# A change to a kernel

A Trainium2 kernel in Tile. Each change is traced through the code before it is run; then its result is given, and at the end why.

## The inputs

The reference program's inputs, by name, type and shape:

~~~text
x: float32 [32, 512, 128]
adj: float32 [512, 512]
L0_gnn_a: float32 [256, 1]
L1_gnn_Wp: float32 [128, 128]
L1_gnn_bp: float32 [128]
L1_gnn_a_src: float32 [128]
L1_gnn_a_dst: float32 [128]
L1_gnn_gat_g: float32 [128]
L1_gnn_gat_b: float32 [128]
L1_gnn_eps: float32 [1]
L1_gnn_W1: float32 [128, 128]
L1_gnn_b1: float32 [128]
L1_gnn_mlp_g: float32 [128]
L1_gnn_mlp_b: float32 [128]
L1_gnn_W2: float32 [128, 128]
L1_gnn_b2: float32 [128]
L2_gnn_W: float32 [2, 128, 128]
L2_gnn_e: float32 [1, 256]
L2_gnn_bias: float32 [128]
L3_gnn_W: float32 [128, 128]
L3_gnn_a_src: float32 [128, 1]
L3_gnn_a_dst: float32 [128, 1]
~~~

## The kernel

This version passes the check below.

~~~python
from contextlib import ExitStack
import concourse.bass as bass
import concourse.tile as tile
from concourse import mybir
from concourse.masks import make_identity
from concourse._compat import with_exitstack
F32 = mybir.dt.float32
AF = mybir.ActivationFunctionType
ALU = mybir.AluOpType
P = 128
LEAKY = 0.2
LN_EPS = 1e-5
L0_EPS = 1e-14
FILL = -3.0e38
LOWEST = -3.4e38
L2_NEG = 9.0e15
@with_exitstack
def tile_gnn_stack(
    ctx: ExitStack,
    tc: tile.TileContext,
    x,
    adj,
    l0_a,
    l1_wp,
    l1_bp,
    l1_a_src,
    l1_a_dst,
    l1_gat_g,
    l1_gat_b,
    l1_eps,
    l1_w1,
    l1_b1,
    l1_mlp_g,
    l1_mlp_b,
    l1_w2,
    l1_b2,
    l2_w,
    l2_e,
    l2_bias,
    l3_w,
    l3_a_src,
    l3_a_dst,
    out,
):
    nc = tc.nc
    B, N, D = x.shape
    NB = N // P
    ME = l2_e.shape[1]
    NK = ME // P
    PSUM = bass.MemoryType.PSUM
    cst = ctx.enter_context(tc.tile_pool(name="cst", bufs=1))
    pre = ctx.enter_context(tc.tile_pool(name="pre", bufs=1))
    big = ctx.enter_context(tc.tile_pool(name="big", bufs=5))
    wk = ctx.enter_context(tc.tile_pool(name="wk", bufs=2))
    sm = ctx.enter_context(tc.tile_pool(name="sm", bufs=3))
    ps = ctx.enter_context(tc.tile_pool(name="ps", bufs=2, space=PSUM))
    def const(shape, name):
        return cst.tile(shape, F32, tag=name, name=name)
    def bank(tag, bufs=2):
        return ps.tile([P, 512], F32, tag=tag, name=f"ps_{tag}", bufs=bufs)
    def blk(c):
        return slice(c * P, (c + 1) * P)
    def blocks(t):
        return t.rearrange("p (c d) -> p c d", c=NB)
    def chunk(tag):
        return big.tile([P, N], F32, tag=tag, name=tag)
    adj_n = [chunk("e1") for c in range(NB)]
    for c in range(NB):
        (nc.sync, nc.scalar)[c % 2].dma_start(adj_n[c], adj[blk(c), :])
    def load_x(b):
        t = wk.tile([P, NB, D], F32, tag="x0", name="x0", bufs=3)
        nc.sync.dma_start(t, x[b].rearrange("(c p) d -> p c d", p=P))
        return t
    def column(src, name):
        t = const([P, 1], name)
        nc.gpsimd.dma_start(t, src)
        return t
    def as_column(v):
        return v.rearrange("(p o) -> p o", o=1)
    def row_bc(v, name):
        t = const([P, D], name)
        nc.gpsimd.dma_start(t, v.partition_broadcast(P))
        return t
    def matrix(src, name):
        t = const([P, D], name)
        nc.sync.dma_start(t, src)
        return t
    a_i = column(l0_a[0:P, :], "a_i")
    a_j = column(l0_a[P : 2 * P, :], "a_j")
    ident = const([P, P], "ident")
    make_identity(nc, ident)
    ones = const([P, P], "ones")
    nc.gpsimd.memset(ones, 1.0)
    nhalf = const([P, NB], "nhalf")
    nc.gpsimd.memset(nhalf, -0.5)
    phalf = const([P, 1], "phalf")
    nc.gpsimd.memset(phalf, 0.5)
    def replicated(col, name):
        t = const([P, P], name)
        nc.vector.tensor_scalar(t, ones, col, None, ALU.mult)
        return t
    a_i_rep = replicated(a_i, "a_i_rep")
    a_j_rep = replicated(a_j, "a_j_rep")
    adj_t = const([P, NB, N], "adj_t")
    for j in range(NB):
        pt = bank("tr")
        for c in range(NB):
            nc.tensor.transpose(pt[:, blk(c)], adj_n[c][:, blk(j)], ident)
        nc.vector.tensor_copy(adj_t[:, j, :], pt)
    C = {}
    def prepare_l1():
        wp = matrix(l1_wp, "wp")
        w1 = matrix(l1_w1, "w1")
        w2 = matrix(l1_w2, "w2")
        bp_col = column(as_column(l1_bp), "bp_col")
        asrc = column(as_column(l1_a_src), "l1_asrc")
        adst = column(as_column(l1_a_dst), "l1_adst")
        eps = column(l1_eps.partition_broadcast(P), "l1_eps")
        C["mlp_g"] = column(as_column(l1_mlp_g), "mlp_g")
        C["mlp_b"] = column(as_column(l1_mlp_b), "mlp_b")
        for k, v in (("bp", l1_bp), ("gat_g", l1_gat_g), ("gat_b", l1_gat_b), ("b1", l1_b1), ("b2", l1_b2)):
            C[k] = row_bc(v, k + "_bc")
        C["wp"], C["w1"], C["w2"] = wp, w1, w2
        vecs = score_vectors(wp, asrc, adst, "l1")
        C["l1_ws"], C["l1_wd_rep"] = vecs
        both = const([P, 1], "l1_both")
        nc.vector.tensor_tensor(both, asrc, adst, ALU.add)
        bp_rep = replicated(bp_col, "bp_rep")
        pc = bank("sm", 1)
        nc.tensor.matmul(pc[:, 0:1], bp_rep, both, start=True, stop=True)
        C["l1_sbias"] = const([P, 1], "l1_sbias")
        nc.vector.tensor_copy(C["l1_sbias"], pc[:, 0:1])
        eps1 = const([P, 1], "eps1")
        nc.vector.tensor_scalar(eps1, eps, 1.0, None, ALU.add)
        a1t = const([P, NB, N], "a1t")
        nc.gpsimd.tensor_copy(a1t, adj_t)
        for c in range(NB):
            nc.vector.scalar_tensor_tensor(
                a1t[:, c, blk(c)], ident, eps1, adj_t[:, c, blk(c)], ALU.mult, ALU.add
            )
        C["a1t"] = a1t
        mask1 = const([P, NB, N], "mask1")
        for c in range(NB):
            nc.vector.tensor_scalar(mask1[:, c, :], adj_n[c], 0.0, FILL, ALU.is_le, ALU.mult)
        C["mask1"] = mask1
    def score_vectors(w, asrc, adst, name):
        pt = bank("tr")
        nc.tensor.transpose(pt[:, 0:P], w, ident)
        wt = const([P, P], name + "_wt")
        nc.vector.tensor_copy(wt, pt[:, 0:P])
        pv = bank("sm", 1)
        nc.tensor.matmul(pv[:, 0:1], wt, asrc, start=True, stop=True)
        nc.tensor.matmul(pv[:, 1:2], wt, adst, start=True, stop=True)
        v = const([P, 2], name + "_wsd")
        nc.vector.tensor_copy(v, pv[:, 0:2])
        return v[:, 0:1], replicated(v[:, 1:2], name + "_wd_rep")
    def prepare_l3():
        w3 = matrix(l3_w, "w3")
        asrc = column(l3_a_src, "l3_asrc")
        adst = column(l3_a_dst, "l3_adst")
        C["w3"] = w3
        C["l3_ws"], C["l3_wd_rep"] = score_vectors(w3, asrc, adst, "l3")
        mask3 = const([P, NB, N], "mask3")
        nc.gpsimd.tensor_copy(mask3, C["mask1"])
        for c in range(NB):
            own = pre.tile([P, P], F32, tag="own", name="own")
            nc.vector.tensor_tensor(own, adj_n[c][:, blk(c)], ident, ALU.add)
            nc.vector.tensor_scalar(mask3[:, c, blk(c)], own, 0.0, FILL, ALU.is_le, ALU.mult)
        C["mask3"] = mask3
    def prepare_l2():
        C["w2_0"] = matrix(l2_w[0], "l2_w0")
        C["w2_1"] = matrix(l2_w[1], "l2_w1")
        C["l2_bias"] = row_bc(l2_bias, "l2_bias_bc")
        e_cols = const([P, NK], "e_cols")
        nc.gpsimd.dma_start(e_cols, l2_e.rearrange("o (c p) -> p (o c)", p=P))
        e_last = const([P, 1], "e_last")
        nc.gpsimd.dma_start(e_last, l2_e[0, ME - 1 : ME].partition_broadcast(P))
        kiota = const([P, ME], "kiota")
        nc.gpsimd.iota(kiota, [[1, ME]], 0, 0, allow_small_or_imprecise_dtypes=True)
        kcol = const([P, NK], "kcol")
        nc.gpsimd.iota(kcol, [[P, NK]], 1, 1, allow_small_or_imprecise_dtypes=True)
        before = const([P, P], "before")
        nc.gpsimd.affine_select(
            out=before, in_=ones, compare_op=ALU.is_gt, fill=0.0, base=0,
            pattern=[[1, P]], channel_multiplier=-1,
        )
        m = [chunk("nm3") for c in range(NB)]
        q = [chunk("e3") for c in range(NB)]
        for c in range(NB):
            nc.vector.tensor_scalar(m[c], adj_n[c], 0.0, None, ALU.is_gt)
            nc.vector.tensor_tensor_scan(q[c], m[c], m[c], 0.0, ALU.add, ALU.max)
        yield
        po = bank("sm", 1)
        for c in range(NB):
            nc.tensor.matmul(po[:, c : c + 1], before, q[c][:, N - 1 : N], start=True, stop=c == 0)
            for d in range(c):
                nc.tensor.matmul(po[:, c : c + 1], ones, q[d][:, N - 1 : N], start=False, stop=d == c - 1)
        off = const([P, NB], "off")
        nc.vector.tensor_copy(off, po[:, 0:NB])
        end = const([P, NB], "end")
        for c in range(NB):
            nc.vector.tensor_tensor(end[:, c : c + 1], off[:, c : c + 1], q[c][:, N - 1 : N], ALU.add)
        rows = [pre.tile([P, ME], F32, tag=f"rows{c}", name=f"rows{c}") for c in range(NB)]
        for c in range(NB):
            upto = pre.tile([P, ME], F32, tag="upto", name="upto")
            nc.vector.tensor_scalar(upto, kiota, end[:, c : c + 1], None, ALU.is_lt)
            nc.vector.scalar_tensor_tensor(rows[c], kiota, off[:, c : c + 1], upto, ALU.is_ge, ALU.mult)
        rows_t = []
        for kc in range(NK):
            pt = bank("tr")
            for c in range(NB):
                nc.tensor.transpose(pt[:, blk(c)], rows[c][:, blk(kc)], ident)
            t = chunk("nm1")
            nc.vector.tensor_copy(t, pt)
            rows_t.append(t)
        yield
        for c in range(NB):
            nc.vector.tensor_scalar(q[c], q[c], off[:, c : c + 1], float(2 * ME), ALU.add, ALU.min)
            nc.vector.tensor_tensor(q[c], q[c], m[c], ALU.mult)
        cols = []
        for kc in range(NK):
            pq = bank("mm")
            for c in range(NB):
                nc.tensor.matmul(pq, rows[c][:, blk(kc)], q[c], start=c == 0, stop=c == NB - 1)
            t = chunk("nm1")
            nc.vector.tensor_scalar(t, pq, kcol[:, kc : kc + 1], e_cols[:, kc : kc + 1], ALU.is_equal, ALU.mult)
            cols.append(t)
        yield
        diag = const([P, NB, P], "l2_diag")
        zs = const([P, NB], "l2_z")
        mx = const([P, NB], "l2_mx")
        for c in range(NB):
            pv = bank("mm")
            for kc in range(NK):
                nc.tensor.matmul(pv, rows_t[kc][:, blk(c)], cols[kc], start=kc == 0, stop=kc == NK - 1)
            nc.vector.tensor_scalar(q[c], q[c], ME + 0.5, e_last, ALU.is_gt, ALU.mult)
            nc.vector.tensor_tensor(q[c], pv, q[c], ALU.add)
            nc.vector.tensor_scalar(m[c], m[c], 1.0, L2_NEG, ALU.subtract, ALU.mult)
            nc.vector.tensor_tensor_reduce(
                q[c], q[c], m[c], 1.0, LOWEST, ALU.add, ALU.max, mx[:, c : c + 1]
            )
        nmx = const([P, NB], "l2_nmx")
        nc.vector.tensor_scalar(nmx, mx, -1.0, None, ALU.mult)
        for c in range(NB):
            nc.scalar.activation(q[c], q[c], AF.Exp, bias=nmx[:, c : c + 1], accum_out=zs[:, c : c + 1])
        rz = const([P, NB], "l2_rz")
        nc.vector.reciprocal(rz, zs)
        for c in range(NB):
            nc.vector.tensor_scalar(q[c], q[c], rz[:, c : c + 1], None, ALU.mult)
            nc.vector.tensor_tensor(diag[:, c, :], q[c][:, blk(c)], ident, ALU.mult)
            nc.vector.tensor_tensor(q[c][:, blk(c)], q[c][:, blk(c)], diag[:, c, :], ALU.subtract)
        yield
        rest_t = const([P, NB, N], "l2_rest_t")
        for j in range(NB):
            pt = bank("tr")
            for c in range(NB):
                nc.tensor.transpose(pt[:, blk(c)], q[c][:, blk(j)], ident)
            nc.scalar.copy(rest_t[:, j, :], pt)
        C["l2_diag"], C["l2_rest_t"] = diag, rest_t
    def moments(y, name):
        st = sm.tile([P, NB, 6], F32, tag="st" + name, name="st" + name)
        mv = sm.tile([P, NB, 2], F32, tag="mv" + name, name="mv" + name)
        for c in range(NB):
            nc.vector.bn_stats(st[:, c, :], y[:, c, :])
        for c in range(NB):
            nc.vector.bn_aggr(mv[:, c, :], st[:, c, :])
        return mv
    def rsqrt(v, name):
        r = sm.tile([P, NB], F32, tag="rs" + name, name="rs" + name)
        nc.gpsimd.tensor_tensor(r, v, nhalf, ALU.pow)
        return r
    def rstd_of(mv, name):
        ve = sm.tile([P, NB], F32, tag="ve" + name, name="ve" + name)
        nc.gpsimd.tensor_scalar(ve, mv[:, :, 1], LN_EPS, None, ALU.add)
        return rsqrt(ve, name)
    def normalise(dst, y, mv, r):
        for c in range(NB):
            nc.vector.tensor_scalar(
                dst[:, c, :], y[:, c, :], mv[:, c, 0:1], r[:, c : c + 1], ALU.subtract, ALU.mult
            )
    def layer_norm(dst, y, name):
        mv = moments(y, name)
        normalise(dst, y, mv, rstd_of(mv, name))
    def transposed(xb, name, engine):
        pt = bank("tr")
        for c in range(NB):
            nc.tensor.transpose(pt[:, blk(c)], xb[:, c, :], ident)
        t = wk.tile([P, N], F32, tag="xt", name="xt" + name, bufs=3)
        engine(t, pt)
        return t
    def node_scalars(xt, col):
        pn = bank("sm", 1)
        for c in range(NB):
            nc.tensor.matmul(pn[:, c : c + 1], xt[:, blk(c)], col, start=True, stop=True)
        return pn[:, 0:NB]
    def add_bc(dst, t, row, engine, op=ALU.add):
        engine.tensor_tensor(dst, t, row.unsqueeze(1).to_broadcast([P, NB, D]), op)
    def masked_softmax(xt, s, wd_rep, mask, name):
        pd = bank("bc", 3)
        nc.tensor.matmul(pd, wd_rep, xt, start=True, stop=True)
        slope = features("t1", 3)
        nc.scalar.mul(slope, pd, LEAKY)
        e = []
        mx = sm.tile([P, NB], F32, tag="mx" + name, name="mx" + name)
        nmx = sm.tile([P, NB], F32, tag="nmx" + name, name="nmx" + name)
        z = sm.tile([P, NB], F32, tag="z" + name, name="z" + name)
        for c in range(NB):
            g = big.tile([P, N], F32, tag="g", name="g", bufs=3)
            nc.gpsimd.tensor_tensor(g, slope, mask[:, c, :], ALU.add)
            t = chunk("e" + name)
            e.append(t)
            nc.scalar.activation(t, pd, AF.Relu, bias=s[:, c : c + 1], scale=1.0 - LEAKY)
            nc.vector.tensor_tensor_reduce(t, t, g, 1.0, LOWEST, ALU.add, ALU.max, mx[:, c : c + 1])
        nc.vector.tensor_scalar(nmx, mx, -1.0, None, ALU.mult)
        for c in range(NB):
            nc.scalar.activation(e[c], e[c], AF.Exp, bias=nmx[:, c : c + 1], accum_out=z[:, c : c + 1])
        return e, z
    def node_tile(tag, bufs=2):
        return wk.tile([P, NB, D], F32, tag=tag, name=tag, bufs=bufs)
    def features(tag, bufs=2):
        return wk.tile([P, N], F32, tag=tag, name=tag, bufs=bufs)
    X = {}
    def layer0(b):
        xb = X.pop((0, b))
        xt = transposed(xb, "0", nc.scalar.copy)
        p_s = bank("bc", 3)
        nc.tensor.matmul(p_s, a_i_rep, xt, start=True, stop=True)
        p_t = bank("bc", 3)
        nc.tensor.matmul(p_t, a_j_rep, xt, start=True, stop=True)
        pn = node_scalars(xt, a_j)
        st = sm.tile([P, 2, 6], F32, tag="st0e", name="st0e")
        mv = sm.tile([P, 2, 2], F32, tag="mv0e", name="mv0e")
        for k, p in enumerate((p_s, p_t)):
            nc.vector.bn_stats(st[:, k, :], p)
            nc.vector.bn_aggr(mv[:, k, :], st[:, k, :])
        tot = sm.tile([P, 2], F32, tag="tot0", name="tot0")
        nc.vector.tensor_tensor(tot, mv[:, 0, :], mv[:, 1, :], ALU.add)
        var = sm.tile([P, 1], F32, tag="var0", name="var0")
        nc.gpsimd.tensor_scalar(var, tot[:, 1:2], L0_EPS, None, ALU.add)
        r = sm.tile([P, 1], F32, tag="r0", name="r0")
        nc.gpsimd.tensor_tensor(r, var, nhalf[:, 0:1], ALU.pow)
        sd = sm.tile([P, 1], F32, tag="sd0", name="sd0")
        nc.gpsimd.tensor_tensor(sd, var, phalf, ALU.pow)
        tb = sm.tile([P, NB], F32, tag="tb0", name="tb0")
        nc.vector.tensor_scalar(tb, pn, tot[:, 0:1], sd, ALU.subtract, ALU.add)
        yield
        z = sm.tile([P, NB], F32, tag="z0", name="z0")
        e = []
        for j in range(NB):
            t = chunk("e0")
            e.append(t)
            nc.vector.scalar_tensor_tensor(t, p_s, tb[:, j : j + 1], adj_t[:, j, :], ALU.add, ALU.mult)
            nc.vector.scalar_tensor_tensor(t, t, LEAKY, t, ALU.mult, ALU.max)
            nc.scalar.activation(t, t, AF.Exp, scale=r, accum_out=z[:, j : j + 1])
        yield
        rz = sm.tile([P, NB], F32, tag="rz0", name="rz0")
        nc.vector.reciprocal(rz, z)
        xs = node_tile("xs0")
        for j in range(NB):
            nc.vector.tensor_scalar(xs[:, j, :], xb[:, j, :], rz[:, j : j + 1], None, ALU.mult)
        po = bank("mm")
        for c in range(NB):
            for j in range(NB):
                nc.tensor.matmul(po[:, blk(c)], e[j][:, blk(c)], xs[:, j, :], start=j == 0, stop=j == NB - 1)
        yield
        y = node_tile("y", 3)
        nc.scalar.activation(y, blocks(po), AF.Tanh, scale=0.5)
        nc.gpsimd.tensor_scalar(y, y, 0.5, 0.5, ALU.mult, ALU.add)
        nc.gpsimd.tensor_tensor(y, y, xb, ALU.add)
        x1 = node_tile("x1")
        layer_norm(x1, y, "0")
        X[1, b] = x1
        yield
    def layer1(b):
        xb = X.pop((1, b))
        xt = transposed(xb, "1", nc.scalar.copy)
        ph = bank("mm")
        for c in range(NB):
            nc.tensor.matmul(ph[:, blk(c)], xt[:, blk(c)], C["wp"], start=True, stop=True)
        h = node_tile("h1")
        add_bc(h, blocks(ph), C["bp"], nc.vector)
        s = sm.tile([P, NB], F32, tag="s1", name="s1")
        nc.vector.tensor_scalar(s, node_scalars(xt, C["l1_ws"]), C["l1_sbias"], 1.0 - LEAKY, ALU.add, ALU.mult)
        yield
        e, z = masked_softmax(xt, s, C["l1_wd_rep"], C["mask1"], "1")
        yield
        nm = []
        for j in range(NB):
            pt = bank("tr")
            for c in range(NB):
                nc.tensor.transpose(pt[:, blk(c)], e[c][:, blk(j)], ident)
            t = chunk("nm1")
            nc.vector.tensor_tensor(t, pt, adj_t[:, j, :], ALU.mult)
            nm.append(t)
        yield
        po = bank("mm")
        for c in range(NB):
            for j in range(NB):
                nc.tensor.matmul(po[:, blk(c)], nm[j][:, blk(c)], h[:, j, :], start=j == 0, stop=j == NB - 1)
        o = blocks(po)
        mv = moments(o, "1g")
        ve = sm.tile([P, NB], F32, tag="ve1g", name="ve1g")
        nc.vector.tensor_tensor(ve, z, z, ALU.mult)
        nc.vector.scalar_tensor_tensor(ve, ve, LN_EPS, mv[:, :, 1], ALU.mult, ALU.add)
        hg = node_tile("hg1")
        normalise(hg, o, mv, rsqrt(ve, "1g"))
        add_bc(hg, hg, C["gat_g"], nc.gpsimd, ALU.mult)
        add_bc(hg, hg, C["gat_b"], nc.gpsimd)
        nc.vector.tensor_scalar(hg, hg, 0.0, None, ALU.max)
        hb = node_tile("hb1")
        add_bc(hb, hg, C["b2"], nc.gpsimd)
        yield
        pg = bank("mm")
        for j in range(NB):
            nc.tensor.matmul(pg, hg[:, j, :], C["a1t"][:, j, :], start=j == 0, stop=j == NB - 1)
        gt = features("t1", 3)
        nc.scalar.copy(gt, pg)
        pz = bank("mm")
        for c in range(NB):
            nc.tensor.matmul(pz[:, blk(c)], gt[:, blk(c)], C["w1"], start=True, stop=True)
        zz = node_tile("zz1")
        add_bc(zz, blocks(pz), C["b1"], nc.vector)
        layer_norm(zz, zz, "1z")
        yield
        pt = bank("tr")
        for c in range(NB):
            nc.tensor.transpose(pt[:, blk(c)], zz[:, c, :], ident)
        zt = features("t1", 3)
        nc.scalar.activation(zt, pt, AF.Relu, bias=C["mlp_b"], scale=C["mlp_g"])
        px = bank("mm")
        for c in range(NB):
            nc.tensor.matmul(px[:, blk(c)], zt[:, blk(c)], C["w2"], start=True, stop=True)
        y = node_tile("y", 3)
        nc.vector.tensor_tensor(y, blocks(px), hb, ALU.add)
        nc.vector.scalar_tensor_tensor(y, y, 0.0, xb, ALU.max, ALU.add)
        x2 = node_tile("x2")
        layer_norm(x2, y, "1")
        X[2, b] = x2
        yield
    def layer2(b):
        xb = X.pop((2, b))
        py = bank("mm")
        for j in range(NB):
            nc.tensor.matmul(py, xb[:, j, :], C["l2_rest_t"][:, j, :], start=j == 0, stop=j == NB - 1)
        rt = features("t2", 3)
        nc.scalar.copy(rt, py)
        pd = bank("mm")
        for c in range(NB):
            nc.tensor.matmul(pd[:, blk(c)], xb[:, c, :], C["l2_diag"][:, c, :], start=True, stop=True)
        dt = features("t2", 3)
        nc.scalar.copy(dt, pd)
        xbias = node_tile("xbias2")
        add_bc(xbias, xb, C["l2_bias"], nc.gpsimd)
        yield
        po = bank("mm")
        for c in range(NB):
            nc.tensor.matmul(po[:, blk(c)], rt[:, blk(c)], C["w2_1"], start=True, stop=False)
            nc.tensor.matmul(po[:, blk(c)], dt[:, blk(c)], C["w2_0"], start=False, stop=True)
        y = node_tile("y", 3)
        nc.vector.tensor_tensor(y, blocks(po), xbias, ALU.add)
        x3 = node_tile("x3")
        layer_norm(x3, y, "2")
        X[3, b] = x3
        yield
    def layer3(b):
        xb = X.pop((3, b))
        xt = transposed(xb, "3", nc.scalar.copy)
        s = sm.tile([P, NB], F32, tag="s3", name="s3")
        nc.vector.tensor_scalar(s, node_scalars(xt, C["l3_ws"]), 1.0 - LEAKY, None, ALU.mult)
        yield
        e, z = masked_softmax(xt, s, C["l3_wd_rep"], C["mask3"], "3")
        yield
        nm = []
        for j in range(NB):
            pt = bank("tr")
            for c in range(NB):
                nc.tensor.transpose(pt[:, blk(c)], e[c][:, blk(j)], ident)
            t = chunk("nm3")
            nc.scalar.copy(t, pt)
            nm.append(t)
        yield
        py = bank("mm")
        for j in range(NB):
            nc.tensor.matmul(py, xb[:, j, :], nm[j], start=j == 0, stop=j == NB - 1)
        yt = features("t1", 3)
        nc.scalar.copy(yt, py)
        po = bank("mm")
        for c in range(NB):
            nc.tensor.matmul(po[:, blk(c)], yt[:, blk(c)], C["w3"], start=True, stop=True)
        rz = sm.tile([P, NB], F32, tag="rz3", name="rz3")
        nc.vector.reciprocal(rz, z)
        o = node_tile("o3")
        for c in range(NB):
            nc.vector.tensor_scalar(o[:, c, :], po[:, blk(c)], rz[:, c : c + 1], None, ALU.mult)
        yield
        ex = node_tile("y", 3)
        nc.vector.tensor_scalar(ex, o, 0.0, None, ALU.min)
        nc.scalar.activation(ex, ex, AF.Exp)
        y = node_tile("y", 3)
        nc.vector.scalar_tensor_tensor(y, o, 0.0, ex, ALU.max, ALU.add)
        nc.vector.scalar_tensor_tensor(y, y, -1.0, xb, ALU.add, ALU.add)
        x4 = node_tile("x4")
        layer_norm(x4, y, "3")
        nc.sync.dma_start(out[b].rearrange("(c p) d -> p c d", p=P), x4)
        yield
    def prepare():
        prepare_l1()
        yield
        yield from prepare_l2()
        prepare_l3()
        yield
    AHEAD = 2
    for b in range(min(AHEAD, B)):
        X[0, b] = load_x(b)
    layers = (layer0, layer1, layer2, layer3)
    for step in range(B + len(layers) - 1):
        if step + AHEAD < B:
            X[0, step + AHEAD] = load_x(step + AHEAD)
        running = [f(step - n) for n, f in reversed(list(enumerate(layers))) if 0 <= step - n < B]
        if step == 0:
            running.append(prepare())
        while running:
            for g in list(running):
                if next(g, g) is g:
                    running.remove(g)
_INS = [
    "x", "adj", "L0_gnn_a", "L1_gnn_Wp", "L1_gnn_bp", "L1_gnn_a_src", "L1_gnn_a_dst", "L1_gnn_gat_g",
    "L1_gnn_gat_b", "L1_gnn_eps", "L1_gnn_W1", "L1_gnn_b1", "L1_gnn_mlp_g", "L1_gnn_mlp_b", "L1_gnn_W2",
    "L1_gnn_b2", "L2_gnn_W", "L2_gnn_e", "L2_gnn_bias", "L3_gnn_W", "L3_gnn_a_src", "L3_gnn_a_dst",
]
def kernel(**inputs):
    import numpy as np
    import concourse.bacc as bacc
    from concourse.bass_utils import run_bass_kernel_spmd
    nc = bacc.Bacc("TRN2", target_bir_lowering=False, num_devices=1)
    arrays, args = {}, []
    for name in _INS:
        a = np.ascontiguousarray(inputs[name])
        arrays[f"in_{name}"] = a
        args.append(nc.dram_tensor(f"in_{name}", a.shape, mybir.dt.from_np(a.dtype), kind="ExternalInput").ap())
    shape = inputs["x"].shape
    args.append(nc.dram_tensor("out", shape, F32, kind="ExternalOutput").ap())
    with tile.TileContext(nc) as tc:
        tile_gnn_stack(tc, *args)
    r = run_bass_kernel_spmd(nc, [arrays], core_ids=[0])
    return r.results[0]["out"]
~~~

## The check

Each version is built for the chip and then run in the instruction-level simulator with its race detector on. The run must end, and the outputs must be finite and agree with the reference within bounds. A version can fail by a data race, a semaphore race, a deadlock, NaN or inf, wrong values, a read of memory that it has not written, or a refusal by the build. The simulator fills memory that was never written with NaN and refuses most reads of bytes that still belong to an earlier tile. Tile gives a tile its slot at its first write; tiles of one tag take their slots in the order in which the code first writes them, while other ready work may be reordered; a deadlock over slots is found when the kernel is built. The race detector takes semaphore waits and drains, with what follows from them, as order. Queue order serves between TensorE's matmuls and transposes, except in the row-tile case below; on another engine it does not order a compute instruction's write after an earlier compute instruction's read, whatever the distance. It also counts as data races, when nothing orders them, two engines on one PSUM bank and 32-partition quadrant, reads included; two matmuls from different row tiles of one tiling mode into one bank and quadrant; and two Pool instructions in which different Q7 cores both read or both write the same 16 partitions, the cores being counted from each operand's start partition. A wait on an engine's compute instruction covers its earlier compute instructions. Most reads of SBUF or PSUM bytes last written under another tensor's name are refused, padding included.

## Change 1, to the kernel above

~~~diff
--- before.py
+++ after.py
@@ -14,6 +14,7 @@
 FILL = -3.0e38
 LOWEST = -3.4e38
 L2_NEG = 9.0e15
+STAGE = "stage"
 @with_exitstack
 def tile_gnn_stack(
     ctx: ExitStack,
@@ -49,8 +50,7 @@
     NK = ME // P
     PSUM = bass.MemoryType.PSUM
     cst = ctx.enter_context(tc.tile_pool(name="cst", bufs=1))
-    pre = ctx.enter_context(tc.tile_pool(name="pre", bufs=1))
-    big = ctx.enter_context(tc.tile_pool(name="big", bufs=5))
+    big = ctx.enter_context(tc.tile_pool(name="big", bufs=1))
     wk = ctx.enter_context(tc.tile_pool(name="wk", bufs=2))
     sm = ctx.enter_context(tc.tile_pool(name="sm", bufs=3))
     ps = ctx.enter_context(tc.tile_pool(name="ps", bufs=2, space=PSUM))
@@ -62,9 +62,12 @@
         return slice(c * P, (c + 1) * P)
     def blocks(t):
         return t.rearrange("p (c d) -> p c d", c=NB)
+    def pairs(tag):
+        t = big.tile([P, NB, N], F32, tag=tag, name=tag, bufs=2)
+        return [t[:, c, :] for c in range(NB)]
     def chunk(tag):
-        return big.tile([P, N], F32, tag=tag, name=tag)
-    adj_n = [chunk("e1") for c in range(NB)]
+        return big.tile([P, N], F32, tag=tag, name=tag, bufs=3)
+    adj_n = pairs("e1")
     for c in range(NB):
         (nc.sync, nc.scalar)[c % 2].dma_start(adj_n[c], adj[blk(c), :])
     def load_x(b):
@@ -95,12 +98,15 @@
     nc.gpsimd.memset(nhalf, -0.5)
     phalf = const([P, 1], "phalf")
     nc.gpsimd.memset(phalf, 0.5)
-    def replicated(col, name):
-        t = const([P, P], name)
+    def features(tag, bufs=2):
+        return wk.tile([P, N], F32, tag=tag, name=tag, bufs=bufs)
+    def scratch():
+        return features("t2", 3)[:, 0:P]
+    def replicated(col, t):
         nc.vector.tensor_scalar(t, ones, col, None, ALU.mult)
         return t
-    a_i_rep = replicated(a_i, "a_i_rep")
-    a_j_rep = replicated(a_j, "a_j_rep")
+    a_i_rep = replicated(a_i, const([P, P], "a_i_rep"))
+    a_j_rep = replicated(a_j, const([P, P], "a_j_rep"))
     adj_t = const([P, NB, N], "adj_t")
     for j in range(NB):
         pt = bank("tr")
@@ -125,7 +131,7 @@
         C["l1_ws"], C["l1_wd_rep"] = vecs
         both = const([P, 1], "l1_both")
         nc.vector.tensor_tensor(both, asrc, adst, ALU.add)
-        bp_rep = replicated(bp_col, "bp_rep")
+        bp_rep = replicated(bp_col, scratch())
         pc = bank("sm", 1)
         nc.tensor.matmul(pc[:, 0:1], bp_rep, both, start=True, stop=True)
         C["l1_sbias"] = const([P, 1], "l1_sbias")
@@ -146,14 +152,14 @@
     def score_vectors(w, asrc, adst, name):
         pt = bank("tr")
         nc.tensor.transpose(pt[:, 0:P], w, ident)
-        wt = const([P, P], name + "_wt")
+        wt = scratch()
         nc.vector.tensor_copy(wt, pt[:, 0:P])
         pv = bank("sm", 1)
         nc.tensor.matmul(pv[:, 0:1], wt, asrc, start=True, stop=True)
         nc.tensor.matmul(pv[:, 1:2], wt, adst, start=True, stop=True)
         v = const([P, 2], name + "_wsd")
         nc.vector.tensor_copy(v, pv[:, 0:2])
-        return v[:, 0:1], replicated(v[:, 1:2], name + "_wd_rep")
+        return v[:, 0:1], replicated(v[:, 1:2], const([P, P], name + "_wd_rep"))
     def prepare_l3():
         w3 = matrix(l3_w, "w3")
         asrc = column(l3_a_src, "l3_asrc")
@@ -163,7 +169,7 @@
         mask3 = const([P, NB, N], "mask3")
         nc.gpsimd.tensor_copy(mask3, C["mask1"])
         for c in range(NB):
-            own = pre.tile([P, P], F32, tag="own", name="own")
+            own = chunk("g")[:, 0:P]
             nc.vector.tensor_tensor(own, adj_n[c][:, blk(c)], ident, ALU.add)
             nc.vector.tensor_scalar(mask3[:, c, blk(c)], own, 0.0, FILL, ALU.is_le, ALU.mult)
         C["mask3"] = mask3
@@ -179,13 +185,13 @@
         nc.gpsimd.iota(kiota, [[1, ME]], 0, 0, allow_small_or_imprecise_dtypes=True)
         kcol = const([P, NK], "kcol")
         nc.gpsimd.iota(kcol, [[P, NK]], 1, 1, allow_small_or_imprecise_dtypes=True)
-        before = const([P, P], "before")
+        before = scratch()
         nc.gpsimd.affine_select(
             out=before, in_=ones, compare_op=ALU.is_gt, fill=0.0, base=0,
             pattern=[[1, P]], channel_multiplier=-1,
         )
-        m = [chunk("nm3") for c in range(NB)]
-        q = [chunk("e3") for c in range(NB)]
+        m = pairs("nm")
+        q = pairs("e3")
         for c in range(NB):
             nc.vector.tensor_scalar(m[c], adj_n[c], 0.0, None, ALU.is_gt)
             nc.vector.tensor_tensor_scan(q[c], m[c], m[c], 0.0, ALU.add, ALU.max)
@@ -200,9 +206,9 @@
         end = const([P, NB], "end")
         for c in range(NB):
             nc.vector.tensor_tensor(end[:, c : c + 1], off[:, c : c + 1], q[c][:, N - 1 : N], ALU.add)
-        rows = [pre.tile([P, ME], F32, tag=f"rows{c}", name=f"rows{c}") for c in range(NB)]
-        for c in range(NB):
-            upto = pre.tile([P, ME], F32, tag="upto", name="upto")
+        rows = [t[:, 0:ME] for t in pairs("e3")]
+        for c in range(NB):
+            upto = chunk("g")[:, 0:ME]
             nc.vector.tensor_scalar(upto, kiota, end[:, c : c + 1], None, ALU.is_lt)
             nc.vector.scalar_tensor_tensor(rows[c], kiota, off[:, c : c + 1], upto, ALU.is_ge, ALU.mult)
         rows_t = []
@@ -210,21 +216,19 @@
             pt = bank("tr")
             for c in range(NB):
                 nc.tensor.transpose(pt[:, blk(c)], rows[c][:, blk(kc)], ident)
-            t = chunk("nm1")
+            t = features("t2", 3)
             nc.vector.tensor_copy(t, pt)
             rows_t.append(t)
         yield
         for c in range(NB):
             nc.vector.tensor_scalar(q[c], q[c], off[:, c : c + 1], float(2 * ME), ALU.add, ALU.min)
             nc.vector.tensor_tensor(q[c], q[c], m[c], ALU.mult)
-        cols = []
+        cols = pairs("nm")
         for kc in range(NK):
             pq = bank("mm")
             for c in range(NB):
                 nc.tensor.matmul(pq, rows[c][:, blk(kc)], q[c], start=c == 0, stop=c == NB - 1)
-            t = chunk("nm1")
-            nc.vector.tensor_scalar(t, pq, kcol[:, kc : kc + 1], e_cols[:, kc : kc + 1], ALU.is_equal, ALU.mult)
-            cols.append(t)
+            nc.vector.tensor_scalar(cols[kc], pq, kcol[:, kc : kc + 1], e_cols[:, kc : kc + 1], ALU.is_equal, ALU.mult)
         yield
         diag = const([P, NB, P], "l2_diag")
         zs = const([P, NB], "l2_z")
@@ -258,7 +262,7 @@
             nc.scalar.copy(rest_t[:, j, :], pt)
         C["l2_diag"], C["l2_rest_t"] = diag, rest_t
     def moments(y, name):
-        st = sm.tile([P, NB, 6], F32, tag="st" + name, name="st" + name)
+        st = sm.tile([P, NB, 6], F32, tag="st", name="st" + name, bufs=6)
         mv = sm.tile([P, NB, 2], F32, tag="mv" + name, name="mv" + name)
         for c in range(NB):
             nc.vector.bn_stats(st[:, c, :], y[:, c, :])
@@ -300,15 +304,14 @@
         nc.tensor.matmul(pd, wd_rep, xt, start=True, stop=True)
         slope = features("t1", 3)
         nc.scalar.mul(slope, pd, LEAKY)
-        e = []
+        e = pairs("e" + name)
         mx = sm.tile([P, NB], F32, tag="mx" + name, name="mx" + name)
         nmx = sm.tile([P, NB], F32, tag="nmx" + name, name="nmx" + name)
         z = sm.tile([P, NB], F32, tag="z" + name, name="z" + name)
         for c in range(NB):
-            g = big.tile([P, N], F32, tag="g", name="g", bufs=3)
+            g = chunk("g")
             nc.gpsimd.tensor_tensor(g, slope, mask[:, c, :], ALU.add)
-            t = chunk("e" + name)
-            e.append(t)
+            t = e[c]
             nc.scalar.activation(t, pd, AF.Relu, bias=s[:, c : c + 1], scale=1.0 - LEAKY)
             nc.vector.tensor_tensor_reduce(t, t, g, 1.0, LOWEST, ALU.add, ALU.max, mx[:, c : c + 1])
         nc.vector.tensor_scalar(nmx, mx, -1.0, None, ALU.mult)
@@ -317,18 +320,14 @@
         return e, z
     def node_tile(tag, bufs=2):
         return wk.tile([P, NB, D], F32, tag=tag, name=tag, bufs=bufs)
-    def features(tag, bufs=2):
-        return wk.tile([P, N], F32, tag=tag, name=tag, bufs=bufs)
-    X = {}
-    def layer0(b):
-        xb = X.pop((0, b))
+    def layer0(xb):
         xt = transposed(xb, "0", nc.scalar.copy)
         p_s = bank("bc", 3)
         nc.tensor.matmul(p_s, a_i_rep, xt, start=True, stop=True)
         p_t = bank("bc", 3)
         nc.tensor.matmul(p_t, a_j_rep, xt, start=True, stop=True)
         pn = node_scalars(xt, a_j)
-        st = sm.tile([P, 2, 6], F32, tag="st0e", name="st0e")
+        st = sm.tile([P, 2, 6], F32, tag="st", name="st0e", bufs=6)
         mv = sm.tile([P, 2, 2], F32, tag="mv0e", name="mv0e")
         for k, p in enumerate((p_s, p_t)):
             nc.vector.bn_stats(st[:, k, :], p)
@@ -345,10 +344,9 @@
         nc.vector.tensor_scalar(tb, pn, tot[:, 0:1], sd, ALU.subtract, ALU.add)
         yield
         z = sm.tile([P, NB], F32, tag="z0", name="z0")
-        e = []
-        for j in range(NB):
-            t = chunk("e0")
-            e.append(t)
+        e = pairs("e0")
+        for j in range(NB):
+            t = e[j]
             nc.vector.scalar_tensor_tensor(t, p_s, tb[:, j : j + 1], adj_t[:, j, :], ALU.add, ALU.mult)
             nc.vector.scalar_tensor_tensor(t, t, LEAKY, t, ALU.mult, ALU.max)
             nc.scalar.activation(t, t, AF.Exp, scale=r, accum_out=z[:, j : j + 1])
@@ -367,12 +365,10 @@
         nc.scalar.activation(y, blocks(po), AF.Tanh, scale=0.5)
         nc.gpsimd.tensor_scalar(y, y, 0.5, 0.5, ALU.mult, ALU.add)
         nc.gpsimd.tensor_tensor(y, y, xb, ALU.add)
-        x1 = node_tile("x1")
+        x1 = node_tile("x1", 4)
         layer_norm(x1, y, "0")
-        X[1, b] = x1
-        yield
-    def layer1(b):
-        xb = X.pop((1, b))
+        return x1
+    def layer1(xb):
         xt = transposed(xb, "1", nc.scalar.copy)
         ph = bank("mm")
         for c in range(NB):
@@ -383,15 +379,13 @@
         nc.vector.tensor_scalar(s, node_scalars(xt, C["l1_ws"]), C["l1_sbias"], 1.0 - LEAKY, ALU.add, ALU.mult)
         yield
         e, z = masked_softmax(xt, s, C["l1_wd_rep"], C["mask1"], "1")
-        yield
-        nm = []
+        yield STAGE
+        nm = pairs("nm")
         for j in range(NB):
             pt = bank("tr")
             for c in range(NB):
                 nc.tensor.transpose(pt[:, blk(c)], e[c][:, blk(j)], ident)
-            t = chunk("nm1")
-            nc.vector.tensor_tensor(t, pt, adj_t[:, j, :], ALU.mult)
-            nm.append(t)
+            nc.vector.tensor_tensor(nm[j], pt, adj_t[:, j, :], ALU.mult)
         yield
         po = bank("mm")
         for c in range(NB):
@@ -409,7 +403,7 @@
         nc.vector.tensor_scalar(hg, hg, 0.0, None, ALU.max)
         hb = node_tile("hb1")
         add_bc(hb, hg, C["b2"], nc.gpsimd)
-        yield
+        yield STAGE
         pg = bank("mm")
         for j in range(NB):
             nc.tensor.matmul(pg, hg[:, j, :], C["a1t"][:, j, :], start=j == 0, stop=j == NB - 1)
@@ -435,10 +429,8 @@
         nc.vector.scalar_tensor_tensor(y, y, 0.0, xb, ALU.max, ALU.add)
         x2 = node_tile("x2")
         layer_norm(x2, y, "1")
-        X[2, b] = x2
-        yield
-    def layer2(b):
-        xb = X.pop((2, b))
+        return x2
+    def layer2(xb):
         py = bank("mm")
         for j in range(NB):
             nc.tensor.matmul(py, xb[:, j, :], C["l2_rest_t"][:, j, :], start=j == 0, stop=j == NB - 1)
@@ -458,26 +450,22 @@
             nc.tensor.matmul(po[:, blk(c)], dt[:, blk(c)], C["w2_0"], start=False, stop=True)
         y = node_tile("y", 3)
         nc.vector.tensor_tensor(y, blocks(po), xbias, ALU.add)
-        x3 = node_tile("x3")
+        x3 = node_tile("x3", 3)
         layer_norm(x3, y, "2")
-        X[3, b] = x3
-        yield
-    def layer3(b):
-        xb = X.pop((3, b))
+        return x3
+    def layer3(xb, b):
         xt = transposed(xb, "3", nc.scalar.copy)
         s = sm.tile([P, NB], F32, tag="s3", name="s3")
         nc.vector.tensor_scalar(s, node_scalars(xt, C["l3_ws"]), 1.0 - LEAKY, None, ALU.mult)
         yield
         e, z = masked_softmax(xt, s, C["l3_wd_rep"], C["mask3"], "3")
-        yield
-        nm = []
+        yield STAGE
+        nm = pairs("nm")
         for j in range(NB):
             pt = bank("tr")
             for c in range(NB):
                 nc.tensor.transpose(pt[:, blk(c)], e[c][:, blk(j)], ident)
-            t = chunk("nm3")
-            nc.scalar.copy(t, pt)
-            nm.append(t)
+            nc.scalar.copy(nm[j], pt)
         yield
         py = bank("mm")
         for j in range(NB):
@@ -503,26 +491,39 @@
         layer_norm(x4, y, "3")
         nc.sync.dma_start(out[b].rearrange("(c p) d -> p c d", p=P), x4)
         yield
+    X = {}
     def prepare():
         prepare_l1()
-        yield
+        yield STAGE
         yield from prepare_l2()
         prepare_l3()
-        yield
-    AHEAD = 2
-    for b in range(min(AHEAD, B)):
-        X[0, b] = load_x(b)
-    layers = (layer0, layer1, layer2, layer3)
-    for step in range(B + len(layers) - 1):
-        if step + AHEAD < B:
-            X[0, step + AHEAD] = load_x(step + AHEAD)
-        running = [f(step - n) for n, f in reversed(list(enumerate(layers))) if 0 <= step - n < B]
-        if step == 0:
-            running.append(prepare())
+    def network(b):
+        x1 = yield from layer0(X.pop(b))
+        yield STAGE
+        x2 = yield from layer1(x1)
+        yield STAGE
+        x3 = yield from layer2(x2)
+        yield STAGE
+        yield from layer3(x3, b)
+    ahead = 2
+    for b in range(min(ahead, B)):
+        X[b] = load_x(b)
+    live = [prepare()]
+    b = 0
+    while live or b < B:
+        if b + ahead < B:
+            X[b + ahead] = load_x(b + ahead)
+        if b < B:
+            live.append(network(b))
+        b += 1
+        running = list(live)
         while running:
             for g in list(running):
-                if next(g, g) is g:
+                said = next(g, "end")
+                if said is not None:
                     running.remove(g)
+                if said == "end":
+                    live.remove(g)
 _INS = [
     "x", "adj", "L0_gnn_a", "L1_gnn_Wp", "L1_gnn_bp", "L1_gnn_a_src", "L1_gnn_a_dst", "L1_gnn_gat_g",
     "L1_gnn_gat_b", "L1_gnn_eps", "L1_gnn_W1", "L1_gnn_b1", "L1_gnn_mlp_g", "L1_gnn_mlp_b", "L1_gnn_W2",
~~~

### Trace

1. Hunks in order. `STAGE` string added. Pool `pre` dropped, `big` default goes to bufs=1. `pairs(tag)` makes [P, NB, N] tiles with bufs=2 for e0, e1, e3 and nm; `chunk` becomes bufs=3 and serves only "g". `adj_n` becomes pairs("e1"). `features` moves up; `scratch()` is a [P, P] view of a t2 tile. `bp_rep`, `wt` and `before` move to scratch; `own` and `upto` move to "g"; `rows` moves to a second e3 tile; `rows_t` goes to t2 and `cols` to nm. The bn_stats tiles share tag "st", bufs=6. Softmax e, layer0 e and nm become pairs. x1 gets 4 slots and x3 gets 3. Layers return tiles and yield STAGE; the driver becomes rounds over `live`.

2. Sizes. `nc.vector.tensor_copy(adj_t[:, j, :], pt)` copies a 512-wide bank into N columns, so N=512, NB=4, D=128. In the passing code `rows_t` and `cols` both lived in nm1 with 5 slots, and `rows_t` is read after all `cols` exist; hence 2·NK ≤ 5, so NK ≤ 2 and ME ≤ 256. Thus `t[:, 0:ME]` fits in 512 columns and `cols[kc]` stays below index 4.

3. The driver by hand. Round 0: live = [prepare, net0]; prepare runs prepare_l1 and says STAGE, so it leaves `running` but stays in `live`; net0 runs layer0 in four turns and says STAGE. Round 1: prepare runs prepare_l2 and prepare_l3 in five turns and ends; net0 does layer1 up to the softmax; net1 does layer0. A middle round r: net r-6 ends layer3, r-5 starts it, r-4 layer2, r-3 the tail of layer1, r-2 its middle, r-1 its head, r layer0. At the end `said == "end"` removes from both lists and the loop stops with `live` empty and b ≥ B. `C["wp"]` and `C["mask1"]` exist from round 0, before net0's layer1 in round 1; `l2_rest_t` and `mask3` exist from round 1, before rounds 4 and 5. Every name is set before use.

4. Do tiles that cross a STAGE have enough slots? x1(b) is written in round b and last read in round b+3 (`y, 0.0, xb`). In round r the new x1(r) needs the slot of x1(r-4), last read in round r-1: four suffice. x2(b): written in b+3, read in b+4, two slots. x3(b): written in b+4, last read in b+6; x3(r-4) takes over x3(r-7)'s slot, done in r-1: three suffice. h1: written in b+1, read in b+2, two slots. hg1 and hb1: written in b+2, read in b+3, two slots. z1 and z3 cross one round with three slots. x0: the load of b+2 takes the slot of b-1, whose layer0 is complete. None of these waits on a later reader.

5. Tag e1. adj_n holds slot one, e(0) takes slot two in round 1, and e(1) in round 2 needs adj_n freed. Its last read is `nc.vector.tensor_tensor(own, adj_n[c]...)`, in round 1 and before that in code. Does `own` wait on e(1)? It waits only for "g" slots of upto and net0's softmax, which need e(0). Afterwards e(r-1) takes over e(r-3), whose transposes ran in round r-1. There is no cycle.

6. Tag e3. q and rows are both live, exactly two slots. The third is layer3's e in round 5; rows ends at the `cols` matmuls and q at the rest transposes in round 1. Closed by round order.

7. Tag nm. m is first, cols second; the third is net0's nm in round 2. m is last read in the `tensor_tensor_reduce`, and cols by the `pv` matmuls, both in round 1. Net0 stops at `yield STAGE` after the softmax in round 1, which is precisely what keeps its nm from coming between m and cols. In steady rounds layer3's nm and layer1's nm are written in turn one and read in turn two: two slots, freed by the next round. Rows 2 and 3 of cols stay unwritten for NK=2, but only `cols[kc]`, kc < NK, is read.

8. Tag t2, three slots: wt, bp_rep, before, rows_t0, rows_t1, l3's wt. wt ends at the `pv` matmuls, bp_rep at `pc`, before at `po`, all ahead of the rows_t copies' code, and l3's wt comes after rows_t's last read. layer2's rt and dt start in round 4. Nothing holds a slot forever.

9. Tag g: each upto is read by the next instruction, each own likewise, each softmax g by its reduce. Tag st: each is read by bn_aggr in the same turn. xt: layer3, layer1 and layer0 take three per round in turn one, and the last reads are in turn two. t1 and y are used within one turn, at most two together.

10. PSUM: tr 2, sm 1, bc 3, mm 2 make eight banks, unchanged. In a round bc is written p_s, p_t, pd(layer3), pd(layer1). p_s is held into turn two, p_t is freed by its bn_stats, and the pds end with their Relus and slope; pd(layer1) gets p_t's bank. layer0's po spans one yield, leaving one mm bank for others, and its Tanh waits only on a y slot. The sm bank is copied or read within the turn. No circular wait appears.

11. Space, bytes per partition. cst: eighteen [P,P]-sized tiles 9216, kiota 1024, five of 8192 = 40960, diag 2048, about 26 small at 32 = 832; sum 54080. big: 4·16384 + 6144 = 71680. wk: x0 3, xt 3, xs0 2, y 3, x1 4, h1 2, hg1 2, hb1 2, zz1 2, x2 2, t1 3, t2 3, xbias2 2, x3 3, o3 2, x4 2 = 40 tiles of 2048 = 81920. sm: st 576, mv 672, rs 576, ve 576, mx, nmx and z 576, layer0 columns 672, s1, s3 and rz3 288 = 3936. Total 211616. The Trainium skill (SBUF) states about 208 KiB usable, so about 1,200 bytes remain. Tight, but it fits on the printed lines.

12. Operands. Views start at partition 0 with unit step, so two-input VectorE operations share a quadrant and Pool cores keep their own partitions. `before` is a 128-column view, fully written by affine_select before `po`; `upto`, `own`, `rows` and `wt` are read only over the columns written. GpSimd gets no new PSUM operand. Transposes and matmuls keep their shapes and start flags.

13. Values. Each layer's arithmetic is unchanged and each net reads its own x1, x2 and x3 through the returns; `layer3(x3, b)` writes `out[b]`. mask3, a1t and rest_t are computed as before.

14. Weighing: no fault was found. The riskiest change is sharing nm between m, cols and both layers' nm, closed by `yield STAGE` after the softmax; the thin space margin is the remaining doubt. The forecast is a pass.

Verdict before the run: it passes the check (chance of passing: 85 in 100).

### Result

The version passed the check.

## Why change 1 passed

A near version deadlocked:

~~~text
DeadlockException: Deadlock detected!
Tile nm_1975 (needed by I-1976, InstTensorTensor from kernel.py::390) is waiting for a slot of tag 'nm' (without tag= or offset=, a tile's tag is its name) of pool 'big' (bufs=6); all of that tag's slots are held by nm_1871, nm_1878, nm_1885, nm_1892, nm_1961, nm_1968.
Tile x0_2316 (needed by I-2317, InstDMACopy from kernel.py::73) is waiting for a slot of tag 'x0' (without tag= or offset=, a tile's tag is its name) of pool 'wk' (bufs=3); all of that tag's slots are held by x0_1152, x0_1485, x0_1864.
[cut]
~~~

From that version to this one (the hunks that bear on the fault; 13 others are left out):

~~~diff
--- before.py
+++ after.py
@@ -63,8 +63,10 @@
     def blocks(t):
         return t.rearrange("p (c d) -> p c d", c=NB)
-    CHUNKS = {"e0": 6, "e1": 8, "e3": 8, "nm": 6, "g": 3}
+    def pairs(tag):
+        t = big.tile([P, NB, N], F32, tag=tag, name=tag, bufs=2)
+        return [t[:, c, :] for c in range(NB)]
     def chunk(tag):
-        return big.tile([P, N], F32, tag=tag, name=tag, bufs=CHUNKS[tag])
-    adj_n = [chunk("e1") for c in range(NB)]
+        return big.tile([P, N], F32, tag=tag, name=tag, bufs=3)
+    adj_n = pairs("e1")
     for c in range(NB):
         (nc.sync, nc.scalar)[c % 2].dma_start(adj_n[c], adj[blk(c), :])
@@ -382,12 +381,10 @@
         e, z = masked_softmax(xt, s, C["l1_wd_rep"], C["mask1"], "1")
         yield STAGE
-        nm = []
+        nm = pairs("nm")
         for j in range(NB):
             pt = bank("tr")
             for c in range(NB):
                 nc.tensor.transpose(pt[:, blk(c)], e[c][:, blk(j)], ident)
-            t = chunk("nm")
-            nc.vector.tensor_tensor(t, pt, adj_t[:, j, :], ALU.mult)
-            nm.append(t)
+            nc.vector.tensor_tensor(nm[j], pt, adj_t[:, j, :], ALU.mult)
         yield
         po = bank("mm")
@@ -464,12 +461,10 @@
         e, z = masked_softmax(xt, s, C["l3_wd_rep"], C["mask3"], "3")
         yield STAGE
-        nm = []
+        nm = pairs("nm")
         for j in range(NB):
             pt = bank("tr")
             for c in range(NB):
                 nc.tensor.transpose(pt[:, blk(c)], e[c][:, blk(j)], ident)
-            t = chunk("nm")
-            nc.scalar.copy(t, pt)
-            nm.append(t)
+            nc.scalar.copy(nm[j], pt)
         yield
         py = bank("mm")
~~~

The place most likely to break is tag `nm`. In a steady round layer3's four blocks and layer1's four are written in turn one, and their readers, `nc.tensor.matmul(py, xb[:, j, :], nm[j], ...)` and layer1's `po` matmuls, come in turn two. The passing version writes each group into one `[P, NB, N]` tile, and `bufs=2` in `pairs` gives both groups a slot.

The near version gave single blocks six slots, `"nm": 6`, where eight are wanted. Its message shows this: four held (`nm_1871` to `nm_1892`), two more (`nm_1961`, `nm_1968`), and an `InstTensorTensor` waiting, which fits layer1's `nc.vector.tensor_tensor(t, pt, adj_t[:, j, :], ALU.mult)` at its third block.

The rest of the cycle is likely, since the message is cut. Layer1's stuck blocks keep both `tr` banks, so the younger net's `transposed` gets none and its `ph` cannot be written. `ph` precedes layer3's `py` among the `mm` first writes, so `py` never frees the four blocks. The `x0` line is likely a consequence.

The deciding rule, that a tag's tiles take slots in code order and a full tag waits, comes from the stated Tile rules and the message. In the original, `nm1` and `nm3` were separate tags of five.

On a chip. No chip run of this version is shown, and a pass in the simulator leaves that open.

The trace in hindsight. The forecast was right. Step 7 decided it: "layer3's nm and layer1's nm are written in turn one and read in turn two: two slots". Step 7's "precisely" is too strong: `prepare` stands first in `live`, so a plain `yield` after the softmax would also put net0's nm after cols in code order. Step 14, though, credits `yield STAGE` after the softmax, and the near version has that line too and still deadlocked; the two whole-tile slots are what decide. Step 11 recounts to 54080 + 71680 + 81920 + 3936 = 211616, about 1,200 below the roughly 212,800 usable, and the build settles the doubt about space. Step 10's "No circular wait appears" is confirmed by the build; it did not follow how `tr` and `mm` banks would link to a short `nm`. No step rested on left-out lines.

To carry over. When separate pipeline stages are made to share one tile tag, count all tiles first written before the first group's readers appear in the code, and compare that with the slots; four plus four into six deadlocked here, while two group-sized tiles into two slots did not.
